# A change to a kernel

A Trainium2 kernel in raw Bass for eight cores. Each change is traced through the code before it is run; then its result is given, and at the end why.

## The inputs

From the reference program:

~~~python
kernel_name = 'mk_vit_tower_d1_tok_img768_r4_8f8e4e'
~~~

The reference program's inputs, by name, type and shape, before any split over the cores:

~~~text
x: float32 [64, 3, 224, 224]
L0_tok_W: float32 [192, 768]
L0_tok_b: float32 [192]
L0_attn_qkv_w: float32 [576, 192]
L0_attn_proj_w: float32 [192, 192]
L0_attn_proj_b: float32 [192]
L0_attn_rpe_w: float32 [16, 8]
L0_ffn_w_fc_sh: float32 [192, 192]
L0_ffn_w_proj_sh: float32 [192, 192]
L0_ffn_w1: float32 [8, 192, 192]
L0_ffn_w2: float32 [8, 192, 192]
L0_ffn_router_w: float32 [8, 192]
L0_ffn_balance_bias: float32 [8]
~~~

## The kernel

This version passes the check below. Parts that the changes do not touch are left out, as marked.

~~~python
import numpy as np
import concourse.bass as bass
from concourse import mybir
from concourse.alu_op_type import AluOpType as ALU
from contextlib import ExitStack
CORES = 8
IMAGES, CHANNELS, SIDE = 64, 3, 224
GRID = 14
PATCH = SIDE // GRID
TOKENS = GRID * GRID
C = 192
HEADS = 12
HD = C // HEADS
EXPERTS = 8
EPS = 1e-5
PAIRS = IMAGES // 2 // CORES
HALF = TOKENS // 2
TILES = 4
PT = 2 * TOKENS
# ... lines 20 to 23 left out
SLOT = 32
GROUPS = HEADS // 4
NEAR = 3
VD = C + HEADS * NEAR
HID = (EXPERTS + 1) * C
HT = (HID + 127) // 128
# ... lines 30 to 33 left out
UNITS = 2 * HEADS // 2
OGROUPS = 2 * GROUPS
PROB_BUFS = 2
SPREAD_BUFS = 4
WARMERS = 3
COPIES = 128 // EXPERTS
EARLY_GATES = 2
ALL_UNITS = PAIRS * UNITS
HEADS_IN_ALL = 2 * ALL_UNITS
SCORES, PROBT = 4, 4
# ... lines 44 to 50 stand in the diff
GATED_AT = {9: (0, 1), 10: (2, 3), 11: (4, 5), 12: (6, 7), 13: (8,), 14: (9, 10), 15: (11,)}
VECTOR_TILES = ((), (), (), (3, 5, 7, 9, 10, 11))
PASS_TILES = ((0, 1, 2, 3, 4), (5, 6, 7, 8), (9, 10, 11, 12, 13))
CHUNKS_AT = {(11, 0): ((0, 0, 0),), (12, 0): ((0, 0, 1),), (13, 0): ((0, 1, 0),), (13, 1): ((0, 1, 1),),
             (14, 0): ((1, 0, 0), (1, 0, 1)), (14, 1): ((1, 1, 0),), (15, 0): ((1, 1, 1),),
             (16, 0): ((2, 0, 0), (2, 0, 1)), (16, 1): ((2, 1, 0),), (17, 0): ((2, 1, 1),)}
# ... lines 57 to 60 left out
SLOTS = PAIRS * UNITS + 18
# ... lines 62 to 67 left out
def buckets():
    alpha, beta, gamma = 1.9, 3.8, 15.2
    at = np.stack(np.meshgrid(np.arange(GRID), np.arange(GRID), indexing="ij"), -1).reshape(-1, 2).astype(np.float64)
    far = np.round(np.sqrt(((at[:, None] - at[None]) ** 2).sum(-1)))
    log = np.minimum(np.round(alpha + np.log(np.maximum(far, 1e-09) / alpha) / np.log(gamma / alpha) * (beta - alpha)), beta)
    b = np.where(far <= alpha, np.round(far).astype(np.int64), log.astype(np.int64))
    return b - b.min()
def window(half, bucket):
    b = buckets()[half * HALF:(half + 1) * HALF]
    cols = np.nonzero((b == bucket).any(0))[0]
    return int(cols.min()), int(cols.max()) + 1
def unit(U):
    return U // UNITS, U % UNITS // (HEADS // 2), U % (HEADS // 2)
def planned(table, S):
    return [(f, n) for f in reversed(range(PAIRS)) for n in table.get(S - UNITS * (f + 1), ())]
def qk_due(S):
    if S == 0:
        return [(0, GROUPS - 1)]
    return [((S - at) // UNITS + 1, g) for g, at in enumerate(QK_AT)
            if (S - at) % UNITS == 0 and 1 <= (S - at) // UNITS + 1 < PAIRS]
def tiles_due(S, part):
    return [(f, i) for f in reversed(range(PAIRS)) for i in TILES_AT.get((S - UNITS * (f + 1), part), ())]
# ... lines 90 to 95 left out
def chunks_due(S, part):
    return [(f, *chunk) for f in range(PAIRS - 1) for chunk in CHUNKS_AT.get((S - UNITS * (f + 1), part), ())]
def added_due(table, S):
    due = [(f, *table[S - UNITS * (f + 1)]) for f in range(PAIRS - 1) if S - UNITS * (f + 1) in table]
# ... lines 100 to 102 left out
def shared_by_parts(S, part):
    uses = [(("fc", f, i), True, True) for f, i in tiles_due(S, part)]
    uses += [(("y", f, group, b), not second, second) for f, group, b, second in chunks_due(S, part)]
    if (S, part) in PATCHES_AT:
        q, t = PATCHES_AT[S, part]
        uses.append((("tok", q, t // 2), t % 2 == 0, t % 2 == 1))
    return uses
def ring_uses(S, part):
    p, s = divmod(S, UNITS)
    f, q = p - 1, p + 1
    keys, last = [], []
    U = S - VALUE_LAG
# ... lines 115 to 127 stand in the diff
        if q < PAIRS and s == XT_AT:
            keys += [("xt", q, 0), ("xt", q, 1)]
        keys += [("qk", pair, g, i) for pair, g in qk_due(S) for i in range(2)]
        if q < PAIRS and s == V_AT[0]:
            keys.append(("v", q, 0))
    return [(key, True, True) for key in keys] + shared_by_parts(S, part) + [(key, True, True) for key in last]
def bank_plan():
    bank_of, before, last = {}, {}, {}
# ... lines 136 to 149 left out
    for S in range(SLOTS):
        for part in range(2):
            for key, opens, closes in ring_uses(S, part):
# ... lines 153 to 167 left out
def vit_kernel(nc, a, out):
# ... lines 169 to 174 left out
    with ctx:
        def sb(name, shape, dt=f32):
            return ctx.enter_context(nc.sbuf_tensor(name, shape, dt))
        def sem(name):
            return ctx.enter_context(nc.semaphore(name))
        w_tok = sb("w_tok", [128, KX, C])
        b_tok = sb("b_tok", [HALF, 1, C])
        w_qk = sb("w_qk", [128, 2, 2, 2 * GROUPS * 128], f32r)
        k_far = sb("k_far", [128, 1])
        w_vd = sb("w_vd", [128, 2, 2, VD], f32r)
        w_proj = sb("w_proj", [128, GROUPS, C])
        w_fc = sb("w_fc", [128, 2, 2, HT * 128], f32r)
        w_out = sb("w_out", [128, HT, C])
        b_rt = sb("b_rt", [HALF, TILES, EXPERTS])
# ... lines 189 to 195 stand in the diff
        h = sb("h", [HALF, PAIRS, TILES, C])
        stats = sb("stats", [HALF, 2, TILES, 6])
        moments = sb("moments", [HALF, 2, TILES, 2])
        var_eps = sb("var_eps", [HALF, 2, TILES])
        minus_mean = sb("minus_mean", [HALF, 2, TILES])
# ... lines 201 to 205 left out
        xt = sb("xt", [128, 3, PT], f32r)
        x2t = sb("x2t", [128, 3, PT], f32r)
        queries = sb("queries", [128, GROUPS, PT], f32r)
        k = sb("k", [128, 2, GROUPS, PT], f32r)
        diff = sb("diff", [HALF, TILES, HEADS * NEAR])
        v = sb("v", [HALF, TILES, HEADS, SLOT])
# ... lines 212 to 217 stand in the diff
        picked = sb("picked", [HALF, TILES, EXPERTS])
        top = sb("top", [HALF, TILES, 8])
        top_at = sb("top_at", [HALF, TILES, 8], u32)
        top_no = sb("top_no", [HALF, TILES, 8])
        kept = sb("kept", [HALF, 2, TILES, EXPERTS])
        weight_sum = sb("weight_sum", [HALF, 3, TILES])
        comb_t = sb("comb_t", [128, PT])
        late_gates = sb("late_gates", [128, RT - EARLY_GATES, PT])
        hid = sb("hid", [128, RT + SHARED, PT])
        high = sb("high", [128, PT], f32r)
# ... lines 228 to 230 left out
        early_gates = w_tok[:].rearrange("q k c -> q (k c)")[:, 0:EARLY_GATES * PT].rearrange("q (j t) -> q j t", j=EARLY_GATES)
# ... lines 232 to 238 left out
        def at(*use):
            return bank[BANK_OF[use]]
        w_tok_in, norm_w_in, qk_w_in, attn_w_in, masks_raw_in, fc_w_in, late_w_in = (
            sem("w_tok_in"), sem("norm_w_in"), sem("qk_w_in"), sem("attn_w_in"), sem("masks_raw_in"), sem("fc_w_in"), sem("late_w_in"))
        x_in = [sem(f"x_in_{t}") for t in range(TILES)]
        masks_ready, fc_high_ready, fc_low_ready = sem("masks_ready"), sem("fc_high_ready"), sem("fc_low_ready")
        warm_in, constants_set = sem("warm_in"), sem("constants_set")
        weights_split, qk_w_split, qk_w_ready, bias_w_ready, bias_w_in = (
            sem("weights_split"), sem("qk_w_split"), sem("qk_w_ready"), sem("bias_w_ready"), sem("bias_w_in"))
        tok_ready, first_h_ready, h_raw_in, h_ready = (
            sem("tok_ready"), sem("first_h_ready"), sem("h_raw_in"), sem("h_ready"))
        stats_ready, moments_ready, factors_in, rstd_ready, norm_ready, xn_written, xn_ready = (
            [sem(name + which) for which in ("_1", "_2")]
            for name in ("stats_ready", "moments_ready", "factors_in", "rstd_ready", "norm_ready", "xn_written", "xn_ready"))
        xt_ready, xt_high_in, xt_in = sem("xt_ready"), sem("xt_high_in"), sem("xt_in")
        qk_ready, qk_high_in, qk_in = sem("qk_ready"), sem("qk_high_in"), sem("qk_in")
        v_ready, diff_in, v_in = sem("v_ready"), sem("diff_in"), sem("v_in")
        scores_ready, biased, max_ready, probs_ready = (
# ... lines 257 to 263 stand in the diff
        routing = sem("routing")
        comb_ready, combt_ready, combt_in = sem("comb_ready"), sem("combt_ready"), sem("combt_in")
        gates_in = [sem(f"gates_in_{n}") for n in range(EXPERTS // 2)]
        gated_ready = sem("gated_ready")
        shared_ready, shared_relu, shared_hid = sem("shared_ready"), sem("shared_relu"), sem("shared_hid")
        fc_ready, r_ready, squared, hid_by_pool, hid_by_vector = (
            sem("fc_ready"), sem("r_ready"), sem("squared"), sem("hid_by_pool"), sem("hid_by_vector"))
        y_ready, y_in, y_stored = sem("y_ready"), sem("y_in"), sem("y_stored")
        fc_raw = hid[:].rearrange("q j t -> q (j t)")[:, 0:2 * HT * 128].rearrange("q (c n) -> q c n", c=2)
        qk_raw = probs_rows[:].rearrange("q a b c t -> q (a b c t)")[:, 0:4 * GROUPS * 128].rearrange("q (c n) -> q c n", c=2)
        masks_raw = [o[0:HALF].rearrange("q a g t -> q (a g t)")[:, 2 * VD:2 * VD + NEAR * TOKENS],
                     probs_t[:].rearrange("q u j t -> q (u j t)")[:, 0:NEAR * TOKENS]]
        w_qo = w_proj[:].rearrange("q g c -> q (g c)")[:, 0:2 * CD].rearrange("q (c n) -> q c n", c=2)
        rpe = hid[:].rearrange("q j t -> q (j t)")[:, 2 * HT * 128:2 * HT * 128 + 6 * HEADS * NEAR].rearrange("q (a c n) -> q a c n", a=3, c=2)
        rpe_m, rpe_f, rpe_d = rpe[:, 0], rpe[:, 1], rpe[:, 2]
        w_vd_in = o[:].rearrange("q a g t -> q (a g t)")[:, 0:2 * VD].rearrange("q (c n) -> q c n", c=2)
        def flat(ap):
            return ap.rearrange("q c n -> q (c n)")
        norm_loads = [(b_tok[:], a["b_tok"]), (ident[:], a["ident"]), (low_rows[:], a["low_rows"])]
# ... lines 283 to 289 stand in the diff
            kind, n = use[0], use[1:]
            if kind == "tok":
                engine.wait_ge(*((first_h_ready, n[1] + 1) if n[0] == 0 else (h_raw_in, 2 * (n[0] - 1) + n[1] + 1)))
            elif kind == "bw":
                engine.wait_ge(bias_w_in, n[0] + 1)
            elif kind == "xt":
                engine.wait_ge(xt_in, 2 * n[0] + n[1] + 1)
            elif kind == "qk":
                engine.wait_ge(qk_in, 2 * GROUPS * n[0] + 2 * n[1] + n[2] + 1)
            elif kind == "v":
                engine.wait_ge(v_in, 2 * n[0] + n[1] + 1)
            elif kind == "scores":
                engine.wait_ge(probs_ready, n[0] + 1)
            elif kind == "probst":
# ... lines 304 to 310 stand in the diff
            elif kind == "x2t":
                engine.wait_ge(x2t_in, 2 * n[0] + n[1] + 1)
            elif kind == "shared":
                engine.wait_ge(shared_relu, SHARED * n[0] + n[1] + 1)
            elif kind == "logits":
                engine.wait_ge(exp_ready, n[0] + 1)
            elif kind == "combt":
                engine.wait_ge(combt_in, n[0] + 1)
            elif kind == "y":
                engine.wait_ge(y_in, PASSES * n[0] + 2 * n[1] + n[2] + 1)
            elif by_vector(*n):
# ... lines 322 to 339 left out
        def _(sp):
# ... lines 341 to 357 left out
            load(late_loads, late_w_in)
            for q in range(2, PAIRS):
                load_x(q)
            def load_gates(f):
# ... lines 362 to 364 left out
                def rows_from(e, rows):
                    return comb_t[e:128:EXPERTS, :].unsqueeze(1).to_broadcast([COPIES, rows // COPIES, PT])
# ... lines 367 to 383 left out
        def _(pool):
            pool.memset(minus_half[:], -0.5).then_inc(constants_set, 1)
            pool.memset(one[:], 1.0).then_inc(constants_set, 1)
            pool.memset(zeros[:], 0.0).then_inc(constants_set, 1)
            pool.memset(v[:], 1.0).then_inc(constants_set, 1)
            pool.wait_ge(constants_set, 4)
            def norm_factors(which, n):
# ... lines 391 to 393 left out
                pool.tensor_tensor(neg_mean[:, which], minus_mean[:, which], rstd[:, which], ALU.mult).then_inc(norm_ready[which], 1)
            def token_bias(q, b):
# ... lines 396 to 398 left out
                pool.tensor_tensor(tiles, tiles, b_tok[:].to_broadcast([HALF, 2, C]), ALU.add).then_inc(h_ready, 1)
# ... lines 400 to 404 left out
            def shared_square(f, n):
                tile = hid[:, RT + n, :]
                pool.wait_ge(shared_relu, SHARED * f + n + 1)
                pool.tensor_tensor(tile, tile, tile, ALU.mult).then_inc(shared_hid, 1)
            def tile_squared(f, i):
# ... lines 410 to 413 left out
                pool.tensor_tensor(tile, tile, tile, ALU.mult).then_inc(squared, 1)
            def tile_gated(f, i):
# ... lines 416 to 420 left out
                pool.tensor_tensor(tile, tile, gates(i), ALU.mult).then_inc(hid_by_pool, 1)
            norm_factors(0, 0)
            pool.wait_ge(masks_raw_in, 16 * len(mask_loads))
            for half in range(2):
                pool.tensor_copy(masks[:, half].rearrange("q m t -> q (m t)"), masks_raw[half]).then_inc(masks_ready, 1)
            for S in range(SLOTS):
                p, s = divmod(S, UNITS)
                f, q = p - 1, p + 1
                if 0 <= f < PAIRS and s == X2T_AT:
# ... lines 430 to 440 left out
                if 0 <= f < PAIRS and s == HIDDEN_AT:
# ... lines 442 to 444 left out
        def _(act):
            def fc_high(j):
                cols = slice(j * 128, (j + 1) * 128)
                act.wait_ge(fc_w_in, 16)
                nc.scalar.copy(w_fc[:, 0, :, cols], fc_raw[:, :, cols]).then_inc(fc_high_ready, 1)
            def h_raw(q, b):
                act.wait_ge(tok_ready, TILES * q + 2 * b + 2)
                nc.scalar.copy(h[:, q, 2 * b:2 * b + 2, :],
                               at("tok", q, b)[0:HALF, 0:2 * C].rearrange("q (t c) -> q t c", t=2)).then_inc(h_raw_in, 1)
            def normalised(which, n, src):
# ... lines 455 to 459 left out
                elif n:
# ... lines 461 to 463 left out
                for t in range(TILES):
                    last = nc.scalar.activation(xn[:, t, 0:C], src[:, t, :], ACT.Identity, bias=neg_mean[:, which, t:t + 1],
# ... lines 466 to 468 left out
                nc.scalar.copy(xn[:, :, C:CD], xn[:, :, CLO:C]).then_inc(xn_ready[which], 1)
            def xt_out(q):
                if q > 1:
                    act.wait_ge(x2t_in, 2 * (q - 1))
                for c in range(2):
                    act.wait_ge(xt_ready, 2 * q + c + 1)
                    nc.scalar.copy(xt[:, 0, :] if c == 0 else high[:], at("xt", q, c)[:, 0:PT]).then_inc(xt_high_in, 1)
            def x2t_out(f):
                act.wait_ge(xt_in, 2 * min(f + 2, PAIRS))
                for c in range(2):
                    act.wait_ge(x2t_ready, 2 * f + c + 1)
                    nc.scalar.copy(x2t[:, 0, :] if c == 0 else high[:], at("x2t", f, c)[:, 0:PT]).then_inc(x2t_high_in, 1)
            def qk_high(q, g):
                act.wait_ge(qk_ready, 2 * GROUPS * q + 2 * g + 1)
                nc.scalar.copy(q_high[:, g, :], at("qk", q, g, 0)[:, 0:PT]).then_inc(qk_high_in, 1)
                act.wait_ge(qk_ready, 2 * GROUPS * q + 2 * g + 2)
                nc.scalar.activation(k[:, 0, g, :], at("qk", q, g, 1)[:, 0:PT], ACT.Identity,
                                     bias=k_far[:, 0:1]).then_inc(qk_high_in, 1)
            def v_out(q, b):
                act.wait_ge(v_ready, 2 * q + b + 1)
                before = UNITS * (q - 1) + UNITS // 2 * (b + 1)
                if q:
                    act.wait_ge(max_ready, 2 * before)
                    act.wait_ge(pv_done, before // 2)
                source = at("v", q, b)[0:HALF, 0:2 * VD].rearrange("q (t c) -> q t c", t=2)
                nc.scalar.copy(diff[:, 2 * b:2 * b + 2, :], source[:, :, C:VD]).then_inc(diff_in, 1)
# ... lines 495 to 500 stand in the diff
                    act.wait_ge(probst_ready, 2 * (U - PROB_BUFS + 1))
# ... lines 502 to 509 stand in the diff
                    act.wait_ge(pv_done, (U - SPREAD_BUFS) // 2 + 1)
                nc.scalar.copy(probs_t[:, U % SPREAD_BUFS, jt, :], bank[PROBT][0:HALF, 0:PT]).then_inc(probst_in, 1)
            def o_out(U):
                pair, img, hp = unit(U)
                act.wait_ge(pv_done, U // 2 + 1)
                if pair > 1:
                    act.wait_ge(proj_ready, 2 * (pair - 1))
                nc.scalar.copy(o[:, pair % 2, hp // 2, img * TOKENS:(img + 1) * TOKENS], at("out", U // 2)[:, 0:TOKENS]).then_inc(o_in, 1)
            def shared_out(f):
                hid_free(act, f, 0)
                for n in range(SHARED):
                    act.wait_ge(shared_ready, SHARED * f + n + 1)
                    if n == 0:
                        if f:
                            gates_used(act, f - 1)
                        nc.scalar.copy(logits_t, at("shared", f, n)[LAST_ROWS:LAST_ROWS + EXPERTS, 0:PT]).then_inc(logits_in, 1)
                    nc.scalar.activation(hid[:, RT + n, :], at("shared", f, n)[:, 0:PT],
                                         ACT.Relu).then_inc(shared_relu, 1)
            def tile_out(f, i):
# ... lines 529 to 532 left out
                nc.scalar.activation(hid[:, i, :], at("fc", f, i)[:, 0:PT], ACT.Relu).then_inc(r_ready, 1)
# ... lines 534 to 539 left out
            v_out(0, 0)
            for S in range(SLOTS):
                p, s = divmod(S, UNITS)
                f, q = p - 1, p + 1
                chain = 0 <= f < PAIRS
                if S < ALL_UNITS:
# ... lines 546 to 551 stand in the diff
                    act.wait_ge(logits_ready, f + 1)
                    nc.scalar.activation(sig[:, 0].rearrange("q t e -> q (t e)"),
                                         at("logits", f)[0:HALF, 0:TILES * EXPERTS], ACT.Exp, scale=-1.0).then_inc(exp_ready, 1)
                for tile in tiles_due(S, 0):
                    tile_out(*tile)
                if chain and s == X2T_AT:
# ... lines 558 to 568 left out
                if chain and s == X2T_AT:
                    x2t_out(f)
                if chain and s == HIDDEN_AT:
                    shared_out(f)
                if chain and s == COMB_AT:
# ... lines 574 to 577 left out
                    nc.scalar.copy(comb_t[:], at("combt", f)[:, 0:PT]).then_inc(combt_in, 1)
# ... lines 579 to 582 left out
                for pair, g in qk_due(S):
                    qk_high(pair, g)
# ... lines 585 to 591 left out
        def _(dve):
            def qk_weights(g):
                def of_group(ap):
                    return ap.rearrange("q c (i g n) -> q c i g n", i=2, g=GROUPS)[:, :, :, g, :]
                raw, high_part, low = of_group(qk_raw), of_group(w_qk[:, 0]), of_group(w_qk[:, 1])
                dve.wait_ge(qk_w_in, 16)
                nc.vector.tensor_scalar(raw[:, :, 0, :], raw[:, :, 0, :], HD ** -0.5, None, ALU.mult).then_inc(qk_w_split, 1)
# ... lines 599 to 602 left out
            def bias_weights():
# ... lines 604 to 606 left out
                nc.vector.tensor_scalar(rpe_d, rpe_d, HD ** -0.5, None, ALU.mult).then_inc(weights_split, 1)
            def value_weights():
                for c in range(2):
                    dve.wait_ge(bias_w_ready, c + 1)
                    nc.vector.tensor_copy(w_vd_in[:, c, C:VD], at("bw", c)[:, 0:HEADS * NEAR]).then_inc(bias_w_in, 1)
# ... lines 612 to 619 left out
            def moments_of(which, n):
# ... lines 621 to 627 left out
                nc.vector.tensor_scalar(minus_mean[:, which], moments[:, which, :, 0], -1.0, None,
                                        ALU.mult).then_inc(factors_in[which], 1)
            def low_part(out_ap, value, high):
                return nc.vector.tensor_tensor(out_ap, value, plain(high), ALU.subtract)
            def stack(out_ap, high, value, which, rows=128):
                return nc.vector.scalar_tensor_tensor(out=out_ap, in0=plain(high), scalar=low_rows[0:rows, which:which + 1],
                                                      in1=value, op0=ALU.mult, op1=ALU.add)
            def h_from(b):
                dve.wait_ge(tok_ready, 2 * b + 2)
                nc.vector.tensor_tensor(
                    h[:, 0, 2 * b:2 * b + 2, :], at("tok", 0, b)[0:HALF, 0:2 * C].rearrange("q (t c) -> q t c", t=2),
                    b_tok[:].to_broadcast([HALF, 2, C]), ALU.add).then_inc(first_h_ready, 1)
            def xt_stacks(q):
                dve.wait_ge(xt_high_in, 2 * q + 1)
                low_part(xt[:, 1, :], at("xt", q, 0)[:, 0:PT], xt[:, 0, :]).then_inc(xt_in, 1)
                dve.wait_ge(xt_high_in, 2 * q + 2)
                stack(xt[:, 2, :], high[:], at("xt", q, 1)[:, 0:PT], LOW_CHI).then_inc(xt_in, 1)
            def qk_low(q, g):
                n = 2 * GROUPS * q + 2 * g
                dve.wait_ge(qk_high_in, n + 1)
                stack(queries[:, g, :], q_high[:, g, :], at("qk", q, g, 0)[:, 0:PT], LOW_HD).then_inc(qk_in, 1)
                dve.wait_ge(qk_high_in, n + 2)
                dve.wait_ge(qk_in, n + 1)
                nc.vector.scalar_tensor_tensor(out=k[:, 1, g, :], in0=at("qk", q, g, 1)[:, 0:PT], scalar=k_far[:, 0:1],
                                               in1=plain(k[:, 0, g, :]), op0=ALU.add, op1=ALU.subtract).then_inc(qk_in, 1)
            def bias(U, e):
                pair, img, hp = unit(U)
                done = 2 * U + e
                scores = at("scores", done)
                dve.wait_ge(scores_ready, U + 1)
                if hp == 0 and e == 0:
                    dve.wait_ge(diff_in, 2 * pair + img + 1)
                for i, m in enumerate((2, 1, 0)):
                    for half in range(2):
                        lo, hi = window(half, m)
                        if i:
                            dve.wait_ge(biased, 6 * done + 2 * i + half - 1)
                        of = (2 * hp + e) * NEAR + m
                        sc = scores[0:HALF, half * TOKENS + lo:half * TOKENS + hi]
                        nc.vector.scalar_tensor_tensor(
                            out=sc, in0=masks[:, half, m, lo:hi],
                            scalar=diff[:, 2 * img + half, of:of + 1], in1=sc,
                            op0=ALU.mult, op1=ALU.add).then_inc(biased, 1)
            def row_max(U, e):
                dve.wait_ge(biased, 12 * U + 6 * e + 6)
                if U >= PROB_BUFS:
                    dve.wait_ge(probs_ready, 2 * (U - PROB_BUFS) + e + 1)
                nc.vector.tensor_reduce(neg_max[:, U % PROB_BUFS, e, :],
# ... lines 676 to 686 stand in the diff
                nc.vector.tensor_tensor(rows, at("proj", f, b)[0:HALF, 0:2 * C].rearrange("q (t c) -> q t c", t=2),
                                        rows, ALU.add).then_inc(h2_ready, 1)
                dve.wait_ge(h2_ready, 2 * f + b + 1)
                statistics(1, h[:, f], b)
            def x2t_stacks(f):
                dve.wait_ge(x2t_high_in, 2 * f + 1)
                low_part(x2t[:, 1, :], at("x2t", f, 0)[:, 0:PT], x2t[:, 0, :]).then_inc(x2t_in, 1)
                dve.wait_ge(x2t_high_in, 2 * f + 2)
                stack(x2t[:, 2, :], high[:], at("x2t", f, 1)[:, 0:PT], LOW_CHI).then_inc(x2t_in, 1)
            def route(f):
# ... lines 697 to 705 left out
                then(nc.vector.reciprocal(sig[:, 2], sig[:, 1]))
                then(nc.vector.tensor_tensor(picked[:], sig[:, 2], b_rt[:], ALU.add), ahead_of_max=True)
# ... lines 708 to 714 left out
                for best in range(2):
                    last = nc.vector.tensor_tensor(hot[:, best], expert_no[:],
                                                   top_no[:, :, best:best + 1].to_broadcast([HALF, TILES, EXPERTS]),
# ... lines 718 to 720 left out
                then(nc.vector.tensor_tensor(kept[:, 1], kept[:, 0], sig[:, 2], ALU.mult))
                then(nc.vector.tensor_reduce(weight_sum[:, 0], kept[:, 1], AX.X, ALU.add))
                then(nc.vector.tensor_scalar(weight_sum[:, 1], weight_sum[:, 0], 1e-20, None, ALU.add))
                nc.vector.reciprocal(weight_sum[:, 2], weight_sum[:, 1]).then_inc(comb_ready, 1)
                dve.wait_ge(comb_ready, 2 * f + 1)
                dve.wait_ge(xt_ready, 2 * min(f + 3, PAIRS))
                nc.vector.tensor_tensor(comb[:], kept[:, 1].unsqueeze(2).to_broadcast([HALF, TILES, COPIES, EXPERTS]),
                                        weight_sum[:, 2].unsqueeze(2).unsqueeze(3).to_broadcast([HALF, TILES, COPIES, EXPERTS]),
                                        ALU.mult).then_inc(comb_ready, 1)
            def gated_square(f, i):
                value, tile = at("fc", f, i)[:, 0:PT], hid[:, i, :]
# ... lines 732 to 734 left out
                nc.vector.scalar_tensor_tensor(out=tile, in0=value, scalar=0.0, in1=gates(i),
                                               op0=ALU.max, op1=ALU.mult).then_inc(gated_ready, 1)
                dve.wait_ge(gated_ready, RT * f + i + 1 - relus(f, i + 1))
                nc.vector.tensor_tensor(tile, value, tile, ALU.mult).then_inc(hid_by_vector, 1)
            def pass_added(f, group, b):
                rows = h[:, f, 2 * b:2 * b + 2, :]
# ... lines 741 to 746 left out
                nc.vector.tensor_tensor(y[:, 2 * b:2 * b + 2, :] if last else rows,
                                        at("y", f, group, b)[0:HALF, 0:2 * C].rearrange("q (t c) -> q t c", t=2),
                                        rows, ALU.add).then_inc(y_in, 1)
            def last_y_out():
                f = PAIRS - 1
                dve.wait_ge(y_stored, 2 * 16 * f)
                for b in range(2):
                    dve.wait_ge(y_ready, PASSES * f + b + 1)
                    nc.vector.tensor_tensor(y[:, 2 * b:2 * b + 2, :],
                                            at("last y", b)[0:HALF, 0:2 * C].rearrange("q (t c) -> q t c", t=2),
# ... lines 757 to 773 left out
            dve.wait_ge(masks_ready, 2)
            for S in range(SLOTS):
                p, s = divmod(S, UNITS)
                f, q = p - 1, p + 1
                chain = 0 <= f < PAIRS
# ... lines 779 to 789 stand in the diff
                    h2_from(f, 1)
                    moments_of(1, f)
                if chain and s == X2T_AT + 1:
                    x2t_stacks(f)
                if q < PAIRS and s == XT_AT + 2:
                    xt_stacks(q)
                if chain and s == LOGITS_AT + 1:
                    route(f)
                if added_due(ADDED_FIRST_AT, S):
                    pass_added(*added_due(ADDED_FIRST_AT, S))
# ... lines 800 to 806 stand in the diff
                    statistics(0, h[:, q], 0)
                    statistics(0, h[:, q], 1)
                    moments_of(0, q)
                if chain and s == PROJ_AT:
                    h2_from(f, 0)
# ... lines 812 to 818 left out
        def _(pe):
            def taken(*use):
                if BEFORE[use]:
                    emptied(pe, BEFORE[use])
                return at(*use)
            def bias_weights():
                pe.wait_ge(weights_split, 2)
                for c in range(2):
                    to = taken("bw", c)
                    for kt, kn in ((0, CLO), (1, CHI)):
                        last = nc.tensor.matmul(to[:, 0:HEADS * NEAR], w_qo[0:kn, kt, c * 128:(c + 1) * 128],
                                                rpe_d[0:kn, kt, :], start=kt == 0, stop=kt == 1)
                    last.then_inc(bias_w_ready, 1)
            def transposes(name, n, ready):
                for c in range(2):
                    to = taken(name, n, c)
                    for t in range(TILES):
                        last = nc.tensor.transpose(to[:, t * HALF:(t + 1) * HALF],
                                                   xn[:, t, c * 128:(c + 1) * 128], ident[0:HALF, 0:HALF])
                    last.then_inc(ready, 1)
            def channels(out_ap, w, xs, stationary_x):
                terms = ((w(0, 0), xs(0), 128), (w(0, 0), xs(1), 128), (w(1, 0), xs(0), 128),
                         (w(0, 1), xs(2), 128), (w(1, 1), xs(2), 128))
                for i, (wa, xa, rows) in enumerate(terms):
                    left, right = (xa, wa) if stationary_x else (wa, xa)
                    last = nc.tensor.matmul(out_ap, left[0:rows], right[0:rows], start=i == 0, stop=i == len(terms) - 1)
                return last
            def patch_products(q, t):
                pe.wait_ge(x_in[t], 16 * q + 16)
                to = taken("tok", q, t // 2) if t % 2 == 0 else at("tok", q, t // 2)
                for kt in range(KX):
                    last = nc.tensor.matmul(to[0:HALF, (t % 2) * C:(t % 2 + 1) * C],
# ... lines 851 to 855 left out
            def qk_products(q, g):
# ... lines 857 to 860 left out
                for i in range(2):
                    cols = slice((i * GROUPS + g) * 128, (i * GROUPS + g + 1) * 128)
                    channels(taken("qk", q, g, i)[:, 0:PT], lambda part, c: w_qk[:, part, c, cols],
                             lambda n: xt[:, n, :], False).then_inc(qk_ready, 1)
            def v_products(q, b):
                pe.wait_ge(xt_in, 2 * q + 2)
                to = taken("v", q, b)
                for t in (2 * b, 2 * b + 1):
                    last = channels(to[0:HALF, (t % 2) * VD:(t % 2 + 1) * VD], lambda part, c: w_vd[:, part, c],
                                    lambda n: xt[:, n, t * HALF:(t + 1) * HALF], True)
                last.then_inc(v_ready, 1)
            def scores(U):
                pair, img, hp = unit(U)
                to = [taken("scores", 2 * U + e) for e in range(2)]
                g, slot = divmod(2 * hp, 4)
                if img == 0:
                    pe.wait_ge(qk_in, 2 * GROUPS * pair + 2 * g + 2)
                both = [slice((slot + e) * SLOT, (slot + e + 1) * SLOT) for e in range(2)]
                keys = slice(img * TOKENS, (img + 1) * TOKENS)
                for half in range(2):
                    rows = slice(img * TOKENS + half * HALF, img * TOKENS + (half + 1) * HALF)
                    for part in range(2):
                        for e in range(2):
                            last = nc.tensor.matmul(to[e][0:HALF, half * TOKENS:(half + 1) * TOKENS], queries[both[e], g, rows],
                                                    k[both[e], part, g, keys], start=part == 0, stop=part == 1)
                last.then_inc(scores_ready, 1)
            def probs_transposed(U, jt):
                if jt == 0:
                    pe.wait_ge(probs_ready, 2 * U + 2)
                to = taken("probst", U, jt)
                for e in range(2):
                    for half in range(2):
                        first = e * TOKENS + half * HALF
                        last = nc.tensor.transpose(to[0:HALF, first:first + HALF],
                                                   probs[:, U % PROB_BUFS, e, half, jt * HALF:(jt + 1) * HALF],
                                                   ident[0:HALF, 0:HALF])
                last.then_inc(probst_ready, 1)
            def values(U):
                pair, img, hp = unit(U)
                pe.wait_ge(probst_in, 2 * U + 2)
                if hp == 1:
                    pe.wait_ge(v_in, 2 * pair + img + 1)
                to = taken("out", U // 2)
                for jt in range(2):
                    for n in range(4):
                        last = nc.tensor.matmul(
                            to[n * SLOT:(n + 1) * SLOT, 0:TOKENS], v[:, 2 * img + jt, 2 * hp - 2 + n, :],
# ... lines 908 to 918 stand in the diff
                for t in (2 * b, 2 * b + 1):
                    for g in range(GROUPS):
                        last = nc.tensor.matmul(to[0:HALF, (t % 2) * C:(t % 2 + 1) * C],
                                                o[:, f % 2, g, t * HALF:(t + 1) * HALF], w_proj[:, g, :],
                                                start=g == 0, stop=g == GROUPS - 1)
                last.then_inc(proj_ready, 1)
            def first_product(to, j):
                return channels(to[:, 0:PT], lambda part, c: w_fc[:, part, c, j * 128:(j + 1) * 128], lambda n: x2t[:, n, :], False)
            def shared_products(f):
# ... lines 928 to 930 left out
                for n, j in enumerate(SHARED_ORDER):
                    first_product(taken("shared", f, n), j).then_inc(shared_ready, 1)
            def logits_transposed(f):
                pe.wait_ge(logits_in, f + 1)
                to = taken("logits", f)
                for t in range(TILES):
                    last = nc.tensor.matmul(to[0:HALF, t * EXPERTS:(t + 1) * EXPERTS],
                                            logits_t[:, t * HALF:(t + 1) * HALF],
                                            ident[LAST_ROWS:LAST_ROWS + EXPERTS, LAST_ROWS:LAST_ROWS + EXPERTS],
                                            start=True, stop=True)
                last.then_inc(logits_ready, 1)
            def gates_transposed(f):
                pe.wait_ge(comb_ready, 2 * f + 2)
                to = taken("combt", f)
                for t in range(TILES):
                    last = nc.tensor.transpose(to[:, t * HALF:(t + 1) * HALF],
                                               comb[:, t].rearrange("q a e -> q (a e)"), ident[0:HALF, 0:HALF])
                last.then_inc(combt_ready, 1)
            def tile_products(f, i):
                first_product(taken("fc", f, i), i).then_inc(fc_ready, 1)
            def second_operands(f, n):
# ... lines 952 to 957 left out
                return hid[:, RT + n if shared else j, :], w_out[:, j, :]
            def second_chunk(f, group, b, second):
                to = at("y", f, group, b) if second else taken("y", f, group, b)
                t = 2 * b + second
                for i, n in enumerate(PASS_TILES[group]):
                    tile, weights = second_operands(f, n)
                    last = nc.tensor.matmul(to[0:HALF, second * C:(second + 1) * C], tile[:, t * HALF:(t + 1) * HALF], weights,
# ... lines 965 to 967 left out
            def last_second_products(tiles):
                operands = [(n, *second_operands(PAIRS - 1, n)) for n in tiles]
                for b in range(2):
                    to = taken("last y", b) if 0 in tiles else at("last y", b)
                    if 0 in tiles:
                        for part in range(4):
                            nc.tensor.matmul(to[0:HALF, part * C // 2:(part + 1) * C // 2], zeros[:, 0:HALF], zeros[:, 0:C // 2],
                                             start=part == 0, stop=False)
                    for n, tile, weights in operands:
                        for t in (2 * b, 2 * b + 1):
                            last = nc.tensor.matmul(to[0:HALF, (t % 2) * C:(t % 2 + 1) * C], tile[:, t * HALF:(t + 1) * HALF],
                                                    weights, start=False, stop=n == HT - 1 and t % 2 == 1)
                    if HT - 1 in tiles:
                        last.then_inc(y_ready, 1)
            def short_products(S):
# ... lines 983 to 991 stand in the diff
                        pe.wait_ge(xn_ready[1], f + 1)
                        transposes("x2t", f, x2t_ready)
                    if s == HIDDEN_AT:
                        shared_products(f)
                    if s == COMB_AT:
# ... lines 997 to 1001 left out
                for pair, g in qk_due(S):
                    qk_products(pair, g)
# ... lines 1004 to 1006 left out
            for n in range(WARMERS):
                nc.tensor.matmul(bank[0][:, 0:PT], late_gates[:, 0, 0:128], late_gates[:, 0, :], start=True, stop=True)
# ... lines 1009 to 1020 left out
            for S in range(SLOTS):
# ... lines 1022 to 1025 left out
                if 0 <= S // UNITS - 1 < PAIRS and S % UNITS == PROJ_AT:
                    projection(S // UNITS - 1, 0)
                if 0 <= S // UNITS - 1 < PAIRS and S % UNITS == LOGITS_AT:
                    logits_transposed(S // UNITS - 1)
                for tile in tiles_due(S, 0):
                    tile_products(*tile)
                for chunk in chunks_due(S, 0):
# ... lines 1033 to 1040 stand in the diff
                    values(S - VALUE_LAG)
                short_products(S)
                for tile in tiles_due(S, 1):
                    tile_products(*tile)
                for chunk in chunks_due(S, 1):
                    second_chunk(*chunk)
# ... lines 1047 to 1050 left out
def lay_out(i):
    f = np.float32
    def two(w):
        return np.ascontiguousarray(np.stack([w[:CLO], np.concatenate([w[CLO:], w[CLO:]])], 1))
    r = {}
    x = i["x"].reshape(CORES * PAIRS, 2, CHANNELS, GRID, PATCH, GRID, PATCH).transpose(0, 2, 4, 6, 1, 3, 5)
    r["x"] = np.ascontiguousarray(x.reshape(CORES, PAIRS, KX, 128, TILES, HALF).transpose(0, 1, 3, 4, 2, 5))
    r["w_tok"] = np.ascontiguousarray(i["L0_tok_W"].T.reshape(KX, 128, C).transpose(1, 0, 2))
    r["b_tok"] = np.ascontiguousarray(np.broadcast_to(i["L0_tok_b"], (HALF, 1, C)))
    w = i["L0_attn_qkv_w"]
    qk = w[:2 * C].T.reshape(C, 2 * GROUPS, 4, HD)
    r["w_qk"] = two(np.concatenate([qk, qk], -1).reshape(C, -1)).reshape(128, -1)
    r["w_qo"] = two(np.concatenate([w[:C], w[:C, CLO:]], 1))
    r["w_v"] = two(np.ascontiguousarray(w[2 * C:].T))
    rpe = i["L0_attn_rpe_w"]
    near, far = np.zeros((HEADS, HD, HEADS, NEAR), f), np.zeros((HEADS, HD, HEADS, NEAR), f)
    k_far = np.ascontiguousarray(np.broadcast_to(rpe[:, NEAR], (4, 2, HD)))
    for n in range(HEADS):
        near[n, :, n, :] = rpe[:, :NEAR]
        far[n, :, n, :] = rpe[:, NEAR:NEAR + 1]
    r["rpe_m"], r["rpe_f"] = two(near.reshape(C, -1)), two(far.reshape(C, -1))
    r["k_far"] = k_far.reshape(128, 1)
    proj = np.zeros((GROUPS, 4, SLOT, C), f)
# ... lines 1074 to 1083 stand in the diff
    fc[:, HID:HID + EXPERTS] = i["L0_ffn_router_w"].T
    r["w_fc"] = two(fc).reshape(128, -1)
    wo = np.zeros((HT * 128, C), f)
    wo[:EXPERTS * C] = i["L0_ffn_w2"].reshape(EXPERTS * C, C)
    wo[EXPERTS * C:HID] = i["L0_ffn_w_proj_sh"]
    r["w_out"] = np.ascontiguousarray(wo.reshape(HT, 128, C).transpose(1, 0, 2))
    r["b_rt"] = np.ascontiguousarray(np.broadcast_to(i["L0_ffn_balance_bias"], (HALF, TILES, EXPERTS)))
    b = buckets().reshape(2, HALF, TOKENS)
    r["masks"] = np.ascontiguousarray(np.stack([b == m for m in range(NEAR)], 2).transpose(1, 0, 2, 3).reshape(HALF, 2, -1).astype(f))
    r["ident"] = np.eye(128, dtype=f)
    row = np.arange(128)
    low = [row >= CHI, row % SLOT >= HD]
    r["low_rows"] = np.where(np.stack(low, 1), -1.0, 0.0).astype(f)
    r["expert_no"] = np.ascontiguousarray(np.broadcast_to(np.arange(EXPERTS, dtype=f), (HALF, TILES, EXPERTS)))
    return r
def kernel(**inputs):
    import concourse.bacc as bacc
    from concourse.bass_utils import run_bass_kernel_spmd
    arrays = lay_out({k: np.asarray(v) for k, v in inputs.items()})
# ... lines 1103 to 1105 left out
    args = {k[3:]: nc.dram_tensor(k, v.shape, mybir.dt.from_np(v.dtype), kind="ExternalInput").ap()
            for k, v in per_core[0].items()}
    out = nc.dram_tensor("out", (PAIRS, TILES, HALF, C), mybir.dt.float32, kind="ExternalOutput").ap()
    vit_kernel(nc, args, out)
    got = run_bass_kernel_spmd(nc, per_core, core_ids=list(range(CORES)))
    return np.concatenate([got.results[c]["out"].reshape(IMAGES // CORES, TOKENS, C) for c in range(CORES)])
~~~

## The check

Each version is built for the chip and then run in the instruction-level simulator with its race detector on. The run must end, and the outputs must be finite and agree with the reference within bounds. A version can fail by a data race, a semaphore race, a deadlock, NaN or inf, wrong values, a read of memory that it has not written, or a refusal by the build. The simulator fills memory that was never written with NaN and refuses most reads of bytes that still belong to an earlier tile.

## Change 1, to the kernel above

~~~diff
--- before.py
+++ after.py
@@ -44,7 +44,7 @@
 RING, WIDE_RING, WIDE_FROM = (5, 6, 7), (5, 6, 7, 2, 3, 4), ALL_UNITS + 4
 Y_LAST = (0, 1)
 VALUE_LAG = 2
-SUMS_AT, SUMS_LAST_AT, PROJ_AT, X2T_AT, HIDDEN_AT, LOGITS_AT, COMB_AT = 0, 2, 3, 4, 5, 6, 7
+INV_AT, INV_LAST_AT, PROJ_AT, X2T_AT, HIDDEN_AT, LOGITS_AT, COMB_AT = 0, 2, 3, 4, 5, 6, 7
 TILES_AT = {(6, 0): (0,), (6, 1): (1,), (7, 0): (2, 3), (7, 1): (4,), (8, 0): (5,), (9, 0): (6, 7), (10, 0): (8,), (11, 0): (9,),
             (12, 0): (10,), (12, 1): (11,)}
 SQUARED_AT = {7: (0, 1), 8: (2, 3, 4), 9: (5,), 10: (6, 7), 11: (8,), 12: (9,), 13: (10, 11)}
@@ -115,13 +115,13 @@
     if part and 0 <= U < ALL_UNITS and U % 2:
         keys.append(("out", U // 2))
     if 0 <= f < PAIRS:
-        chain = {(SUMS_AT, 1): [("sums", f, 0), ("sums", f, 1)],
+        chain = {(INV_AT, 1): [("inv", f, 0), ("inv", f, 1)],
                  (PROJ_AT, 0): [("proj", f, 0)], (PROJ_AT, 1): [("proj", f, 1)],
                  (X2T_AT, 1): [("x2t", f, 0), ("x2t", f, 1)], (HIDDEN_AT, 1): [("shared", f, n) for n in range(SHARED)],
                  (LOGITS_AT, 0): [("logits", f)], (COMB_AT, 1): [("combt", f)]}
         keys += chain.get((s, part), [])
-        if (s, part) == (SUMS_LAST_AT, 0):
-            last.append(("sums", f, 2))
+        if (s, part) == (INV_LAST_AT, 0):
+            last.append(("inv", f, 2))
     if part:
         if p < PAIRS and s == V_AT[1]:
             keys.append(("v", p, 1))
@@ -189,7 +189,6 @@
         masks = sb("masks", [HALF, 2, NEAR, TOKENS], mybir.dt.uint8)
         ident = sb("ident", [128, 128])
         low_rows = sb("low_rows", [128, 2])
-        sum_rows = sb("sum_rows", [128, 128])
         expert_no = sb("expert_no", [HALF, TILES, EXPERTS])
         one = sb("one", [HALF, 1])
         x = sb("x", [128, TILES, KX, HALF])
@@ -212,6 +211,9 @@
         zeros = sb("zeros", [1, 128])
         probs_rows = sb("probs", [128, PROB_BUFS, 2, 2, TOKENS])
         neg_max = sb("neg_max", [HALF, PROB_BUFS, 2, 2])
+        prob_sum = sb("prob_sum", [HALF, 2, TILES, HEADS])
+        inv_sum = sb("inv_sum", [HALF, TILES, HEADS])
+        inv_wide = sb("inv_wide", [HALF, TILES, HEADS, SLOT])
         probs_t = sb("probs_t", [HALF, SPREAD_BUFS, 2, 2 * TOKENS])
         o = sb("o", [128, 2, GROUPS, PT])
         routes = sb("routes", [HALF, 5, TILES, EXPERTS])
@@ -257,7 +259,7 @@
             sem("scores_ready"), sem("biased"), sem("max_ready"), sem("probs_ready"))
         probst_ready, probst_in = sem("probst_ready"), sem("probst_in")
         pv_done, o_in = sem("pv_done"), sem("o_in")
-        sums_ready, inverse_in, o_normed = sem("sums_ready"), sem("inverse_in"), sem("o_normed")
+        inv_ready, inv_wide_in, inv_spread, o_normed = sem("inv_ready"), sem("inv_wide_in"), sem("inv_spread"), sem("o_normed")
         proj_ready, h2_ready = sem("proj_ready"), sem("h2_ready")
         x2t_ready, x2t_high_in, x2t_in, logits_in, logits_ready, exp_ready = (
             sem("x2t_ready"), sem("x2t_high_in"), sem("x2t_in"), sem("logits_in"), sem("logits_ready"), sem("exp_ready"))
@@ -283,7 +285,7 @@
         attn_loads = [(rpe_m, a["rpe_m"]), (rpe_f, a["rpe_f"]), (w_qo, a["w_qo"]), (k_far[:], a["k_far"]),
                       (w_vd_in[:, :, 0:C], a["w_v"])]
         mask_loads = [(masks_raw[half], a["masks"][:, half]) for half in range(2)]
-        late_loads = [(sum_rows[:], a["sum_rows"]), (expert_no[:], a["expert_no"]), (w_proj[:], a["w_proj"]), (b_rt[:], a["b_rt"]), (w_out[:], a["w_out"])]
+        late_loads = [(expert_no[:], a["expert_no"]), (w_proj[:], a["w_proj"]), (b_rt[:], a["b_rt"]), (w_out[:], a["w_out"])]
         def plain(ap):
             return ap.bitcast(f32)
         def emptied(engine, use):
@@ -304,7 +306,7 @@
                 engine.wait_ge(probst_in, 2 * n[0] + n[1] + 1)
             elif kind == "out":
                 engine.wait_ge(o_in, n[0] + 1)
-            elif kind == "sums":
+            elif kind == "inv":
                 engine.wait_ge(o_normed, GROUPS * n[0] + n[1] + 1)
             elif kind == "proj":
                 engine.wait_ge(h2_ready, 2 * n[0] + n[1] + 1)
@@ -495,6 +497,7 @@
                 nc.scalar.copy(v[:, 2 * b:2 * b + 2, :, 0:HD],
                                source[:, :, 0:C].rearrange("q t (n d) -> q t n d", d=HD)).then_inc(v_in, 1)
             def exponentials(U, e):
+                pair, img, hp = unit(U)
                 scores = at("scores", 2 * U + e)
                 act.wait_ge(max_ready, 2 * U + e + 1)
                 if e == 0 and U >= PROB_BUFS:
@@ -502,8 +505,14 @@
                 for half in range(2):
                     last = nc.scalar.activation(
                         probs[:, U % PROB_BUFS, e, half, :], scores[0:HALF, half * TOKENS:(half + 1) * TOKENS], ACT.Exp,
-                        bias=neg_max[:, U % PROB_BUFS, e, half:half + 1])
+                        bias=neg_max[:, U % PROB_BUFS, e, half:half + 1],
+                        accum_out=prob_sum[:, pair % 2, 2 * img + half, 2 * hp + e:2 * hp + e + 1])
                 last.then_inc(probs_ready, 1)
+            def inv_widened(f):
+                act.wait_ge(inv_ready, f + 1)
+                if f:
+                    act.wait_ge(inv_spread, GROUPS * f)
+                nc.scalar.copy(inv_wide[:], inv_sum[:].unsqueeze(3).to_broadcast([HALF, TILES, HEADS, SLOT])).then_inc(inv_wide_in, 1)
             def probst_out(U, jt):
                 act.wait_ge(probst_ready, 2 * U + jt + 1)
                 if jt == 0 and U >= SPREAD_BUFS:
@@ -546,6 +555,8 @@
                     exponentials(S, 0)
                 if 0 <= S - 1 < ALL_UNITS:
                     probst_out(S - 1, 0)
+                if chain and s == INV_AT:
+                    inv_widened(f)
                 if S == 0:
                     qk_high(0, 1)
                 if chain and s == LOGITS_AT:
@@ -676,11 +687,10 @@
                                         at("scores", 2 * U + e)[0:HALF, 0:PT].rearrange("q (i t) -> q i t", i=2), AX.X, ALU.max,
                                         negate=True).then_inc(max_ready, 1)
             def o_norm(f, g):
-                dve.wait_ge(sums_ready, GROUPS * f + g + 1)
-                sums, rows = at("sums", f, g)[:, 0:PT], o[:, f % 2, g, :]
-                nc.vector.reciprocal(sums, sums).then_inc(inverse_in, 1)
-                dve.wait_ge(inverse_in, GROUPS * f + g + 1)
-                nc.vector.tensor_tensor(rows, rows, sums, ALU.mult).then_inc(o_normed, 1)
+                dve.wait_ge(inv_spread, GROUPS * f + g + 1)
+                rows = o[:, f % 2, g, :]
+                dve.wait_ge(o_in, OGROUPS * f + GROUPS + g + 1)
+                nc.vector.tensor_tensor(rows, rows, at("inv", f, g)[:, 0:PT], ALU.mult).then_inc(o_normed, 1)
             def h2_from(f, b):
                 dve.wait_ge(proj_ready, 2 * f + b + 1)
                 rows = h[:, f, 2 * b:2 * b + 2, :]
@@ -779,11 +789,14 @@
                 if S < ALL_UNITS:
                     bias(S, 0)
                     row_max(S, 0)
+                if chain and s == INV_AT:
+                    dve.wait_ge(probs_ready, 2 * UNITS * (f + 1))
+                    nc.vector.reciprocal(inv_sum[:], prob_sum[:, f % 2]).then_inc(inv_ready, 1)
                 if S == 0:
                     qk_low(0, 1)
                 for pair, g in qk_due(S - 1):
                     qk_low(pair, g)
-                if chain and s == SUMS_AT + 1:
+                if chain and s == INV_AT + 1:
                     o_norm(f, 0)
                     o_norm(f, 1)
                 if chain and s == PROJ_AT + 1:
@@ -800,7 +813,7 @@
                 if S < ALL_UNITS:
                     bias(S, 1)
                     row_max(S, 1)
-                if chain and s == SUMS_LAST_AT:
+                if chain and s == INV_LAST_AT:
                     o_norm(f, 2)
                 if q < PAIRS and s == LN1_AT:
                     dve.wait_ge(h_ready, 2 * q)
@@ -908,11 +921,13 @@
                             probs_t[:, (U - 1 + n // 2) % SPREAD_BUFS, jt, n % 2 * TOKENS:(n % 2 + 1) * TOKENS],
                             start=jt == 0, stop=jt == 1)
                 last.then_inc(pv_done, 1)
-            def sums_spread(f, g):
-                pe.wait_ge(o_in, OGROUPS * f + GROUPS + g + 1)
-                if g == 0:
-                    pe.wait_ge(late_w_in, 16 * len(late_loads))
-                nc.tensor.matmul(taken("sums", f, g)[:, 0:PT], sum_rows[:], o[:, f % 2, g, :], start=True, stop=True).then_inc(sums_ready, 1)
+            def inverse_spread(f, g):
+                pe.wait_ge(inv_wide_in, f + 1)
+                to = taken("inv", f, g)
+                for t in range(TILES):
+                    last = nc.tensor.transpose(to[:, t * HALF:(t + 1) * HALF],
+                                               inv_wide[:, t, 4 * g:4 * g + 4, :].rearrange("q e d -> q (e d)"), ident[0:HALF, 0:HALF])
+                last.then_inc(inv_spread, 1)
             def projection(f, b):
                 pe.wait_ge(o_normed, GROUPS * (f + 1))
                 to = taken("proj", f, b)
@@ -983,9 +998,9 @@
                 p, s = divmod(S, UNITS)
                 f, q = p - 1, p + 1
                 if 0 <= f < PAIRS:
-                    if s == SUMS_AT:
-                        sums_spread(f, 0)
-                        sums_spread(f, 1)
+                    if s == INV_AT:
+                        inverse_spread(f, 0)
+                        inverse_spread(f, 1)
                     if s == PROJ_AT:
                         projection(f, 1)
                     if s == X2T_AT:
@@ -1033,8 +1048,8 @@
                     second_chunk(*chunk)
                 if (S, 0) in PATCHES_AT:
                     patch_products(*PATCHES_AT[S, 0])
-                if 0 <= S // UNITS - 1 < PAIRS and S % UNITS == SUMS_LAST_AT:
-                    sums_spread(S // UNITS - 1, 2)
+                if 0 <= S // UNITS - 1 < PAIRS and S % UNITS == INV_LAST_AT:
+                    inverse_spread(S // UNITS - 1, 2)
                 if 0 <= S - 1 < ALL_UNITS:
                     probs_transposed(S - 1, 1)
                 if 0 <= S - VALUE_LAG < ALL_UNITS and (S - VALUE_LAG) % 2:
@@ -1074,10 +1089,6 @@
     proj[:, :, :HD] = i["L0_attn_proj_w"].T.reshape(GROUPS, 4, HD, C)
     proj[0, 0, HD] = i["L0_attn_proj_b"]
     r["w_proj"] = np.ascontiguousarray(proj.reshape(GROUPS, 128, C).transpose(1, 0, 2))
-    sums = np.zeros((4, SLOT, 4, SLOT), f)
-    for n in range(4):
-        sums[n, HD, n, :] = 1.0
-    r["sum_rows"] = sums.reshape(128, 128)
     fc = np.zeros((C, HT * 128), f)
     fc[:, :EXPERTS * C] = i["L0_ffn_w1"].transpose(1, 0, 2).reshape(C, EXPERTS * C)
     fc[:, EXPERTS * C:HID] = i["L0_ffn_w_fc_sh"]
~~~

### Trace

1. Hunks in order.
- Constants: `SUMS_AT, SUMS_LAST_AT` become `INV_AT, INV_LAST_AT`, values 0 and 2.
- `ring_uses`: key `"sums"` becomes `"inv"` at the same slots and parts.
- Buffers: `sum_rows` [128,128] goes. `prob_sum` [98,2,4,12], `inv_sum` [98,4,12] and `inv_wide` [98,4,12,32] come.
- Semaphores: `sums_ready`, `inverse_in` go; `inv_ready`, `inv_wide_in`, `inv_spread` come.
- `late_loads` drops from five entries to four. `emptied` tests `"inv"`.
- ACT: `exponentials` gains `accum_out`; `inv_widened` is new, called at `INV_AT`.
- DVE: `o_norm` is rewritten; a reciprocal is added at `INV_AT`.
- PE: `sums_spread` becomes `inverse_spread`, four transposes; its waits on `o_in` and `late_w_in` go.
- `lay_out` drops `sum_rows`.

2. Do the sums index what the reciprocal reads? `unit(U)` gives img 0..1 and hp 0..5. The write goes to `prob_sum[:, pair % 2, 2 * img + half, 2 * hp + e:...]`. U=0, e=0: tiles 0 and 1, head 0. U=7, e=1: img 1, hp 1, tiles 2 and 3, head 3. U=11, e=1: tiles 2 and 3, head 11. All 48 columns are written on 98 partitions before `reciprocal(inv_sum[:], prob_sum[:, f % 2])`. Each activation covers one query half with 196 keys in the free dimension, so its accumulator is a softmax denominator. The Trainium skill's ScalarE page lists an accumulator output and says it adds fp32 results along the free dimension. The operand is legal.

3. Is the reciprocal held until all sums exist? `dve.wait_ge(probs_ready, 2 * UNITS * (f + 1))`: f=0 needs 24, f=1 needs 48, f=3 needs 96. Each unit increments twice, on its second half's activation. Units 0..11 give exactly 24, so `exponentials(11, 1)` has issued its final activation. ACT is strict FIFO, so no later increment can stand in for an earlier one. For f=3 there are no units after 47, and 96 is reached without them.

4. Can slot 12 lock? DVE does `bias(12,0)`, `row_max(12,0)`, then waits for 24. Unit 11's exponentials need `max_ready` 24, which DVE posted in slot 11. ACT does `exponentials(12,0)`, then `probst_out(11,0)`, then `inv_widened(0)` waits for `inv_ready` 1. The reciprocal needs nothing from `inv_widened`. PE reaches `inverse_spread(0,0)` inside `short_products(12)` and waits for `inv_wide_in` 1. The printed lines form no cycle.

5. Are the new buffers reused safely? `prob_sum` slot 0 is rewritten from U=24. ACT has already passed `act.wait_ge(inv_ready, 1)` in slot 12, so the reciprocal of f=0 is complete. `inv_sum` is rewritten in slot 24 for f=1; DVE waited for `inv_spread` in `o_norm(0,g)`, which follows PE's `inv_wide_in` wait, so the ACT read has ended. `inv_wide` is rewritten for f=1 after `act.wait_ge(inv_spread, GROUPS * f)` = 3, all three groups transposed. All three reuses have a completed increment between them.

6. Does the transpose put the right inverse on the right row? For g=1, `inv_wide[:, t, 4:8, :]` is [98, 4, 32], flattened to 128 columns, and gives [128, 98] at `t * HALF`. Rows 32n..32n+31 carry head 4+n. `o_out` writes group `hp // 2`, and `values` puts head `2 * hp - 2 + n` at `n * SLOT`; hp=3 gives heads 4..7 in group 1. The columns are `img * TOKENS + half * HALF` = t*98. Row HD of slot 0 still becomes sum times inverse, about 1, for the projection bias. Four transposes of 98 fp32 columns occupy 1568 bytes, inside one 2 KiB bank. Nothing accumulates there, so their flags do no harm.

7. Is `o` complete before the multiply, given that PE no longer waits for it? `dve.wait_ge(o_in, OGROUPS * f + GROUPS + g + 1)`: f=0 needs 4, 5, 6 for g=0, 1, 2; f=3 needs 22, 23, 24. The increments number six per pair, with image 1 in the last three. That is the same threshold, moved to the engine that touches `o`. The multiply has one PSUM input and one SBUF input, which is legal. Before the bank is reused, `emptied` waits for `o_normed, GROUPS * n[0] + n[1] + 1`, counting the same three per pair. These close.

8. Which waits went with the removed PE block? `pe.wait_ge(o_in, ...)` has its replacement in step 7. The other was:
`if g == 0: pe.wait_ge(late_w_in, 16 * len(late_loads))`.
`late_loads` still carries `(w_proj[:], a["w_proj"])` and `(w_out[:], a["w_out"])`, loaded through `load(late_loads, late_w_in)`. No added line waits for `late_w_in`. So what orders PE's first read of `w_proj` after the DMA?

9. `projection` is printed in full: `pe.wait_ge(o_normed, GROUPS * (f + 1))`, `taken("proj", f, b)`, then matmuls with `w_proj[:, g, :]`. For f=0 it waits for `o_normed` 3. Back along that chain: `o_norm` waits for `inv_spread` and `o_in`; `inverse_spread` waits for `inv_wide_in`; `inv_widened` waits for `inv_ready`; the reciprocal waits for `probs_ready`. None waits for `late_w_in`. The old chain had it before `sums_ready`, and so before every `o_normed`. The bank wait in `taken` concerns an earlier PSUM user, not SBUF weights.

10. Could another printed wait cover it? `x_in` waits in `patch_products` count other semaphores, and the skill's DMA page says completion is not FIFO per issuing engine and only the full semaphore count shows landing. `w_qo` aliases `w_proj`, so those bytes first hold the query weights, then the DMA overwrites them; a read without order could also take old weights. Lines 1009 to 1020, 1022 to 1025 and DVE's 757 to 773 are left out and could hold such a wait; none on `late_w_in` is printed. `route` and the `w_out` reads come after slot 15, so a wait there would be too late for `w_proj`.

11. Space: 384 + 192 + 6144 bytes added, 512 removed, about 6 KiB net per partition. The total cannot be formed from the printed parts.

12. Weighing: sums, layout, reuse and deadlock checks close. The likely unordered pair is the late DMA write of `w_proj` against PE's `projection(0, 0)` read in slot 15. Even if the transfer lands long before that slot, no wait on `late_w_in` says so, and the race detector should report it on any schedule. `w_out` lacks the same wait later. A hidden wait or a space refusal remains a smaller possibility. The forecast is a data race on `w_proj`.

Verdict before the run: it fails with a data race (chance of passing: 13 in 100).

### Result

The version failed with a semaphore race.

~~~text
SemaphoreRace: The program ends on core 0 but no engine of the core is ordered after these semaphore increments. Wait for each on core 0 before the program ends (a plain Pool drain also waits for Pool's own DMAs):
  semaphore $106 late_w_in: SP (I-78) (incremented it to 16), SP (I-79) (incremented it to 32), SP (I-80) (incremented it to 48), SP (I-81) (incremented it to 64)
~~~

## Trying a fix

Steps 8 and 9 found this fault: semaphore $106 `late_w_in` reaches 64 through SP's I-78 to I-81, 16 for each of the four `late_loads`, and the deleted `sums_spread` held its wait. `projection`, first reader of `w_proj`, must supply it.

~~~diff
--- before.py
+++ after.py
@@ -931,4 +931,6 @@
             def projection(f, b):
                 pe.wait_ge(o_normed, GROUPS * (f + 1))
+                if b == 0:
+                    pe.wait_ge(late_w_in, 16 * len(late_loads))
                 to = taken("proj", f, b)
                 for t in (2 * b, 2 * b + 1):
~~~

The wait for 64 precedes every `w_proj` read and the later `w_out` reads on PE. Through `proj_ready`, which `h2_from` awaits, it also covers DVE's `b_rt` and `expert_no` reads in `route`. The count matches the four increments, and the old wait came earlier, in slot 12, so a new lock is unlikely. The buffers' space was evidently accepted. A second race or a numeric difference hidden by the first report remains possible. Chance of passing: 90 in 100.

The patched version passed the check.

The run confirms that the restored wait clears the report and that nothing hidden fails the check; the patched version was not run on a chip. It cures the fault and keeps the whole change. For f above 0 the wait finds the count already at 64, so it adds no order. "must supply it" is too strong: the same wait at `g == 0` in `inverse_spread` would also precede the `w_proj` matmuls.

## Why change 1 failed

The deciding rule is stated by the message: some engine of the core must be ordered after these semaphore increments before the program ends. Before the change, PE's wait in `sums_spread` supplied that order, and `sums_ready` and `o_normed` carried it on to DVE and back to PE's `projection`.

The message names no access to `w_proj`, so a data race on it is not shown by the run.

The Trainium skill's DMA page says that only the full semaphore count shows that data landed. The run does not show when the loads land.

The trace in hindsight. Steps 8 and 9 found the lost wait, but step 12 drew the wrong class of failure from it: "The forecast is a data race on `w_proj`", with the claim that the detector "should report it on any schedule". No step asked what becomes of `late_w_in` itself. The increments of `load(late_loads, late_w_in)` stayed, and nothing printed was ordered after them. That is a fault of the semaphore, separate from the order of the bytes and independent of when the reads come.

The ranking therefore assumed, unchecked, that the access pair would be reported. The `w_proj` and `w_out` reads follow the same added wait in the patched version. The counts in steps 3, 5 and 7 hold on recount, as does the net growth of about 6 KiB in step 11.

To carry over. When a change deletes a block that holds the last wait on a DMA semaphore whose loads remain, check the semaphore as well as the loaded bytes: increments that no engine is ordered after by the program's end are a semaphore race for this checker.
